# A change to a kernel

A Trainium2 kernel in raw Bass. Each change is traced through the code before it is run; then its result is given, and at the end why.

## The inputs

From the reference program:

~~~python
kernel_name = 'mk_adaln_d1_jaxref_r8_4649f5'
~~~

The reference program's inputs, by name, type and shape:

~~~text
L0_attn_x: float32 [4, 512, 256]
L0_attn_attn_norm_w: float32 [256]
L0_attn_ffn_norm_w: float32 [256]
L0_attn_w_qkv: float32 [768, 256]
L0_attn_w_o: float32 [256, 256]
L0_attn_w_up: float32 [1024, 256]
L0_attn_w_down: float32 [256, 512]
L0_ffn_Wg: float32 [704, 256]
L0_ffn_Wu: float32 [704, 256]
L0_ffn_Wd: float32 [256, 704]
L0_ffn_Wr: float32 [8, 256]
L0_ffn_Ag: float32 [8, 16, 256]
L0_ffn_Bg: float32 [8, 704, 16]
L0_ffn_Au: float32 [8, 16, 256]
L0_ffn_Bu: float32 [8, 704, 16]
L0_ffn_Ad: float32 [8, 16, 704]
L0_ffn_Bd: float32 [8, 256, 16]
L0_c: float32 [4, 256]
L0_wmod: float32 [256, 1536]
~~~

## The kernel

This version passes the check below. Parts that the changes do not touch are left out, as marked.

~~~python
from contextlib import ExitStack
import numpy as np
import concourse.bass as bass
from concourse import mybir
ALU = mybir.AluOpType
ACT = mybir.ActivationFunctionType
F32 = mybir.dt.float32
F32R = mybir.dt.float32r
BF16 = mybir.dt.bfloat16
AX_X = mybir.AxisListType.X
P = 128
B, S, D = 4, 512, 256
KT = D // P
HEADS, HD = 32, 8
# ... lines 15 to 18 left out
E, R = 8, 16
# ... lines 20 to 23 left out
GH = 4
HALF = HEADS // 2
GQ = HALF // GH
BLOCKS = S // BLOCK
# ... lines 28 to 57 left out
    for kt in range(KT):
# ... lines 59 to 89 left out
    def __init__(self, sem, per_row, before=0):
        self.sem, self.per_row, self.before = sem, per_row, before
    def count(self, row, k, ahead=0):
        return row * self.per_row + (self.before + k + ahead * self.per_row)
# ... lines 94 to 98 left out
        self.std, self.rstd, self.where = std, rstd, where
def adaln_kernel(nc, x, smalls, wmod, wsplit, wplain, consts, masks, out):
    with ExitStack() as ctx:
        def sb(name, shape, dt=F32):
            return ctx.enter_context(nc.sbuf_tensor(name, shape, dt))
        def signal(name, per_row, before=0):
# ... lines 105 to 113 left out
        mod = sb("mod", [P, 6 * KT])
        front_mod = sb("front_mod", [P, 2 * KT])
        gate_tmp = sb("gate_tmp", [P, 2 * KT * B])
        h_next = sb("h_next", [P, KT, S])
        h = sb("h", [P, KT, S])
        n_hi = sb("n_hi", [P, KT, S], F32R)
        n_lo = sb("n_lo", [P, KT, S], F32R)
        q_st = sb("q_st", [P, HEADS // GH, S], F32R)
        k_st = sb("k_st", [P, HEADS // GH, S], F32R)
        k_wide = sb("k_wide", [P, 2, GH, P], F32R)
        head_of = sb("head_of", [P, GH])
        head_sums = sb("head_sums", [P, GQ, GH])
        v_ex = sb("v_ex", [P, HALF, P // 4])
        ones_ex = sb("ones_ex", [P, GQ, P // 4])
        arena = sb("arena", [P, 10, S])
        with nc.sbuf_tensor("tile_f", [P, 16, S], F32) as tile_f:
            pass
        arena_r = sb("arena_r", [P, 16, S], F32R)
        logits = sb("logits", [P, S // P, E])
        l_max = sb("l_max", [P, S // P])
        l_sum = sb("l_sum", [P, S // P])
        l_exp = sb("l_exp", [P, S // P, E])
        rank = sb("rank", [P, S // P, E])
# ... lines 137 to 142 stand in the diff
            width = SPLIT[name][1] if name in SPLIT else KT * P
            return w_hi[:, at:at + width], w_lo[:, at:at + width]
        def plain(name):
            at, width = PLAIN[name]
            return w_plain[:, at:at + width]
        def con(name):
            at, width = CONST[name]
            return const[:, at:at + width]
        xc = arena[:, 0:2, :]
        sq = arena[:, 2:4, :]
        tile_sum = arena[:, 2, :]
# ... lines 154 to 159 left out
        hidden = arena[:, 6:10, :]
        silu_out = [arena[:, 2 + i, :] for i in range(2)]
# ... lines 162 to 168 stand in the diff
        stages = [region.rearrange("p a s -> p (a s)") for region in (
            tile_f[:, 8:12, :], tile_f[:, 12:16, :], tile_f[:, 0:4, :], arena[:, 6:10, :], arena[:, 0:4, :],
            tile_f[:, 6:8, :])]
        q_ex = [arena_r[:, 4 * i:4 * i + 4, :].rearrange("p g (h s) -> p g h s", h=GH) for i in range(2)]
        q_high, k_high = n_hi, n_lo
        rope_hl = [(arena_r[:, 8 + 2 * i, :], arena_r[:, 9 + 2 * i, :]) for i in range(4)]
        spread_t = [pair_tmp[0], pair_tmp[1], arena[:, 9, :], arena[:, 3, :]]
        lora_tmp = [tile_f[:, i, :] for i in (4, 6, 10, 11)]
# ... lines 177 to 194 left out
        front, rest = [Norm(
            [signal(f"{name}_{what}", per_row) for what, per_row in (
                ("sum_ready", 3), ("mean_ready", 1), ("centred", 1), ("sq_ready", 2), ("square_mean", 2),
                ("std_ready", 2), ("rstd_ready", 2), ("rstd_spread", 2), ("scaled", KT), ("shifted", 1),
                ("rms_normed", KT), ("n_hi_ready", inputs * KT), ("n_lo_ready", inputs * KT))],
            sb(f"{name}_std", [P, S // P]), sb(f"{name}_rstd", [P, S // P]), where)
# ... lines 201 to 205 left out
        qk_copied = signal("qk_copied", 4)
        swapped = signal("swapped", 4)
        cos_done = signal("cos_done", 4)
        sin_done = signal("sin_done", 4)
        rope_done = signal("rope_done", 4)
        rope_hi = signal("rope_hi", 4)
        rope_lo = signal("rope_lo", 4)
        stacked = [signal(f"stacked{i}", PARTS * GQ * 16) for i in range(4)]
        v_proj = signal("v_proj", 2)
# ... lines 215 to 271 left out
        slot_of = {fill: n % 3 for n, fill in enumerate(fills)}
        freed_by = {"s1": max_done, "t": max_rows, "s2": exp_done}
# ... lines 274 to 279 stand in the diff
            return bank[:, where, 0:6 * KT * B].rearrange("p (c b) -> p c b", b=B)
        def value_places():
            tile, step = P // 4, GH * P // 4 + HD
            flat = v_ex[:].rearrange("p j c -> p (j c)")
            whole = flat[:, 0:(GQ - 1) * step + (GH - 1) * tile + HD]
            return bass.AP(whole.tensor, whole.offset, [whole.ap[0], [step, GQ], [tile, GH], [1, HD]])
        def one_places():
            step = P // 4 + HD
            flat = ones_ex[:].rearrange("p g c -> p (g c)")
            whole = flat[:, 0:(GQ - 1) * step + HD]
            return bass.AP(whole.tensor, whole.offset, [whole.ap[0], [step, GQ], [1, HD]])
        def half_stacked(engine, row, half, ahead):
            for i in (2 * half, 2 * half + 1):
                engine.wait_ge(stacked[i].sem, stacked[i].count(row, PARTS * GQ * 16, ahead))
        def stack_tile(engine, row, i, ahead):
            half, is_k = i // 2, i % 2
            engine.wait_ge(rope_hi.sem, rope_hi.count(row, i + 1, ahead))
            engine.wait_ge(rope_lo.sem, rope_lo.count(row, i + 1, ahead))
            if engine is nc.gpsimd:
                nc.gpsimd.tensor_tensor(pool_mark[:], con("one"), con("one"), ALU.mult)
# ... lines 300 to 307 left out
        def _(sp):
# ... lines 309 to 322 left out
            for half in range(2):
                for hh in range(GH):
                    rows = wplain[:, at + half * D:at + (half + 1) * D].rearrange("(g h d) c -> h g d c", h=GH, d=HD)
# ... lines 326 to 335 left out
            def highs_back(i, row, ahead):
                half, is_k = i // 2, i % 2
# ... lines 338 to 364 left out
            sp.wait_ge(v_proj.sem, v_proj.count(0, 2))
# ... lines 366 to 373 left out
        def _(pool):
            def tile_sums(norm, src):
                nc.gpsimd.tensor_tensor(tile_sum, src[:, 0, :], src[:, 1, :], ALU.add).then_inc(norm.sum_ready.sem, 1)
# ... lines 377 to 387 stand in the diff
                    tile = high_back[2 * half + 1]
                    pool.wait_ge(tile.sem, tile.count(row, GQ * 16, ahead))
# ... lines 390 to 393 left out
                nc.gpsimd.tensor_tensor(k_wide[:, u % 2], k_high[:, half, blk * P:(blk + 1) * P].bitcast(F32)
                                        .unsqueeze(1).broadcast_to([P, GH, P]),
                                        head_of[:].unsqueeze(2).broadcast_to([P, GH, P]), ALU.mult)\
                    .then_inc(k_spread.sem, 1)
            def spread_queries(row, u):
                blk, half = u % BLOCKS, u // BLOCKS
                if u in (0, BLOCKS):
                    half_stacked(pool, row, half, 0)
# ... lines 402 to 404 left out
                src = q_st[0:KS, half * GQ:(half + 1) * GQ, blk * P:(blk + 1) * P].bitcast(F32)
# ... lines 406 to 411 left out
            def spread_values(row, u, ahead):
                blk, half = u % BLOCKS, u // BLOCKS
# ... lines 414 to 420 left out
                nc.gpsimd.tensor_tensor(value_places(), values,
                                        con("one").unsqueeze(2).unsqueeze(3).broadcast_to([P, GQ, GH, HD]),
                                        ALU.mult).then_inc(v_spread.sem, 1)
            def first_units(row, ahead):
                pool.wait_ge(rope_lo.sem, rope_lo.count(row, 4, ahead))
# ... lines 426 to 430 left out
            def row_steps(row, last):
# ... lines 432 to 445 left out
                        square_sums(front, row, 0 if u == 4 else 1, 1)
                square_sums(rest, row, 0, 0)
# ... lines 448 to 458 stand in the diff
            tile_sums(front, h_next)
            pool.wait_ge(front.sum_ready.sem, 1)
# ... lines 461 to 466 left out
            nc.gpsimd.memset(one_places(), 1.0).then_inc(ones_set.sem, 1)
            for n in range(2):
# ... lines 469 to 475 stand in the diff
            pool.wait_ge(heads_known.sem, 2)
            first_units(0, 0)
# ... lines 478 to 481 left out
        def _(act):
# ... lines 483 to 497 left out
            def shift(norm, row, ahead, to, src, columns):
                for t in range(KT):
                    act.wait_ge(norm.scaled.sem, norm.scaled.count(row, t + 1, ahead))
# ... lines 501 to 509 left out
            def copy_qk(row, i, ahead):
                act.wait_ge(qk_proj.sem, qk_proj.count(row, i + 1, ahead))
                if i >= 2:
                    act.wait_ge(swapped.sem, swapped.count(row, i - 1, ahead))
                    act.wait_ge(cos_done.sem, cos_done.count(row, i - 1, ahead))
                nc.scalar.copy(qk_sb[:, i % 2, :], bank[:, 3 + i % 2, :]).then_inc(qk_copied.sem, 1)
            def rope_high(row, i, ahead):
                act.wait_ge(rope_done.sem, rope_done.count(row, i + 1, ahead))
                nc.scalar.copy(rope_hl[i][0], roped[:, i % 2, :]).then_inc(rope_hi.sem, 1)
            def copy_v(row, i, ahead):
                act.wait_ge(v_proj.sem, v_proj.count(row, i + 1, ahead))
                nc.scalar.copy(arena[:, 4 + i, :], bank[:, 7 if i == 0 else 1, :]).then_inc(v_copied.sem, 1)
            def rms_highs(norm, row, ahead):
                for t in range(KT):
                    act.wait_ge(norm.rms_normed.sem, norm.rms_normed.count(row, t + 1, ahead))
                    nc.scalar.copy(n_hi[:, t, :], xc[:, t, :]).then_inc(norm.n_hi_ready.sem, 1)
            def second_norm_highs():
                for t in range(KT):
                    nc.scalar.copy(n_hi[:, t, :], xc[:, t, :]).then_inc(rest.n_hi_ready.sem, 1)
            def front_projections(row, ahead):
                rms_highs(front, row, ahead)
                copy_qk(row, 0, ahead)
                if ahead:
                    nc.scalar.preload_act_table(ACT.Sqrt)
                    act.wait_ge(rest.centred.sem, rest.centred.count(row, 1))
                    squares(rest, 1, xc)
                copy_qk(row, 1, ahead)
                rope_high(row, 0, ahead)
                copy_qk(row, 2, ahead)
                rope_high(row, 1, ahead)
                if ahead:
                    deviation(rest, row, 1, 0)
                copy_qk(row, 3, ahead)
                rope_high(row, 2, ahead)
                if ahead:
                    act.wait_ge(x2_ready.sem, x2_ready.count(row, KT))
                copy_v(row, 0, ahead)
                if ahead:
                    shift(rest, row, 0, xc, xc, mod[:, 3 * KT:4 * KT])
                    act.wait_ge(v_proj.sem, v_proj.count(row, 2, ahead))
                    second_norm_highs()
                rope_high(row, 3, ahead)
                copy_v(row, 1, ahead)
            def max_to_rows(row, u):
                blk, half = u % BLOCKS, u // BLOCKS
                act.wait_ge(max_t.sem, max_t.count(row, u + 1))
                src = slot(("t", u))[MROW:KS, 0, :].rearrange("p (g s) -> p g s", s=P)
                nc.scalar.copy(q_st[MROW:KS, half * GQ:(half + 1) * GQ, blk * P:(blk + 1) * P], src)\
                    .then_inc(max_rows.sem, 1)
            def row_steps(row, last):
                for u in range(AHEAD):
                    max_to_rows(row, u)
                for u in range(UNITS):
                    if not last and u == 5:
                        deviation(front, row, 0, 1)
                    for a in range(2):
# ... lines 566 to 569 left out
                        nc.scalar.activation(prob[a], slot(("s2", n)).rearrange("p a s -> p (a s)"),
                                             ACT.Exp, scale=SCALE).then_inc(exp_done.sem, 1)
# ... lines 572 to 590 left out
                nc.scalar.copy(mlp_rstd, bank[:, rest.where, :]).then_inc(mlp_rstd_ready.sem, 1)
# ... lines 592 to 626 left out
                    nc.scalar.copy(ff_hl[j % 4][0][0:width], pair_tmp[j % 2][0:width]).then_inc(ff_hi.sem, 1)
                def copy_pick(kind):
                    act.wait_ge(pick_t.sem, pick_t.count(row, kind + 1))
                    nc.scalar.copy(picks_t[kind], bank[:, 6 + kind % 2, :]).then_inc(pick_copied.sem, 1)
                gate_silu(0)
                act.wait_ge(rest.n_lo_ready.sem, rest.n_lo_ready.count(row, 2 * KT))
                copy_pick(0)
                copy_pick(1)
                for i in range(4):
                    if i == 2:
# ... lines 637 to 669 left out
        def _(dve):
# ... lines 671 to 674 left out
            nc.vector.memset(mod[:], 0.0).then_inc(out_ready.sem, 1)
            def head_columns():
                dve.wait_ge(const_loaded.sem, 16)
                nc.vector.tensor_reduce(head_sums[:], con("ident").rearrange("p (g h d) -> p g h d", h=GH, d=HD),
                                        AX_X, ALU.add).then_inc(heads_known.sem, 1)
# ... lines 680 to 682 left out
            def front_columns():
# ... lines 684 to 688 left out
                nc.vector.tensor_scalar(part, part, 1.0, None, ALU.add).then_inc(mod_steps.sem, 1)
                dve.wait_ge(mod_steps.sem, 2)
            def other_columns():
# ... lines 692 to 696 left out
                nc.vector.tensor_scalar(part, part, 1.0, None, ALU.add).then_inc(mod_steps.sem, 1)
                for n, c in enumerate((2, 5)):
                    part = mod_all[:, c * KT:(c + 1) * KT, :]
                    sign = gate_tmp[:, n * KT * B:(n + 1) * KT * B].rearrange("p (t b) -> p t b", b=B)
                    nc.vector.tensor_scalar(sign, part, 0.0, 2.0, ALU.is_ge, ALU.mult).then_inc(mod_steps.sem, 1)
                    dve.wait_ge(mod_steps.sem, 5 + 4 * n)
                    nc.vector.scalar_tensor_tensor(part, part, -1.0, part, ALU.mult, ALU.max).then_inc(mod_steps.sem, 1)
# ... lines 704 to 706 left out
                    nc.vector.scalar_tensor_tensor(part, sign, -1.0, part, ALU.add, ALU.mult).then_inc(mod_steps.sem, 1)
# ... lines 708 to 715 left out
            def centre(norm, row, ahead, to, src):
                dve.wait_ge(norm.mean_ready.sem, norm.mean_ready.count(row, 1, ahead))
                for t in range(KT):
                    last = nc.vector.tensor_tensor(to[:, t, :], src[:, t, :], bank[:, norm.where, :], ALU.subtract)
                last.then_inc(norm.centred.sem, 1)
            def inverse(norm, row, n, ahead):
                dve.wait_ge(norm.std_ready.sem, norm.std_ready.count(row, n + 1, ahead))
                nc.vector.reciprocal(norm.rstd[:], norm.std[:]).then_inc(norm.rstd_ready.sem, 1)
            def scale(norm, row, n, ahead, to, src, columns, done):
                dve.wait_ge(norm.rstd_spread.sem, norm.rstd_spread.count(row, n + 1, ahead))
                for t in range(KT):
                    nc.vector.scalar_tensor_tensor(to[:, t, :], src[:, t, :], columns[:, t:t + 1],
                                                   bank[:, norm.where, :], ALU.mult, ALU.mult).then_inc(done.sem, 1)
            def n_lows(norm, row, n, ahead):
                for t in range(KT):
                    dve.wait_ge(norm.n_hi_ready.sem, norm.n_hi_ready.count(row, n * KT + t + 1, ahead))
                    nc.vector.tensor_tensor(n_lo[:, t, :], xc[:, t, :], n_hi[:, t, :].bitcast(F32), ALU.subtract)\
                        .then_inc(norm.n_lo_ready.sem, 1)
# ... lines 734 to 736 left out
            def front_scale(row, ahead):
                dve.wait_ge(front_mod_ready.sem, front_mod_ready.count(row, 1, ahead))
                scale(front, row, 0, ahead, h_next, h_next, front_mod[:, KT:2 * KT], front.scaled)
            def front_rms(row, ahead):
# ... lines 741 to 781 stand in the diff
                    dve.wait_ge(max_t.sem, max_t.count(row, u))
                for a in range(2):
                    n = 2 * u + a
# ... lines 785 to 788 left out
            def row_steps(row, is_last):
                dve.wait_ge(out_ready.sem, out_ready.count(row, 0))
                nc.vector.tensor_copy(mod[:], mod_all[:, :, bass.ds(row, 1)].rearrange("p c b -> p (c b)"))\
                    .then_inc(mod_row.sem, 1)
                def normalise(u):
                    blk, half = u % BLOCKS, u // BLOCKS
# ... lines 795 to 823 left out
                for t in range(KT):
                    dve.wait_ge(o_proj.sem, o_proj.count(row, t + 1))
                    nc.vector.tensor_tensor(h[:, t, :], h[:, t, :], bank[:, t, :], ALU.add).then_inc(x1_ready.sem, 1)
# ... lines 827 to 849 left out
                if not is_last:
# ... lines 851 to 854 left out
                for t in range(KT):
                    nc.vector.scalar_tensor_tensor(x_res[:, t, :], h[:, t, :], mod[:, 2 * KT + t:2 * KT + t + 1],
                                                   x_res[:, t, :], ALU.mult, ALU.add).then_inc(residual_ready.sem, 1)
                for t in range(KT):
                    dve.wait_ge(residual_ready.sem, residual_ready.count(row, t + 1))
                    dve.wait_ge(down_ready.sem, down_ready.count(row, t + 1))
                    nc.vector.scalar_tensor_tensor(h[:, t, :], bank[:, t, :], mod[:, 2 * KT + t:2 * KT + t + 1],
                                                   mlp_rstd, ALU.mult, ALU.mult).then_inc(down_scaled.sem, 1)
                    dve.wait_ge(down_scaled.sem, down_scaled.count(row, t + 1))
                    nc.vector.tensor_tensor(h[:, t, :], h[:, t, :], x_res[:, t, :], ALU.add).then_inc(x2_ready.sem, 1)
                if is_last:
                    centre(rest, row, 0, xc, h)
                    inverse(rest, row, 1, 0)
                    scale(rest, row, 1, 0, xc, xc, mod[:, 4 * KT:5 * KT], rest.scaled)
                    n_lows(rest, row, 1, 0)
                else:
                    dve.wait_ge(front.n_lo_ready.sem, front.n_lo_ready.count(row, KT, 1))
                    front_rope(row, 1)
                steps = [0]
                def step(ins):
                    steps[0] += 1
                    ins.then_inc(l_steps.sem, 1)
                    return steps[0]
# ... lines 878 to 880 left out
                nc.vector.tensor_copy(logits[:], bank[:, 3, 0:S // P * E].rearrange("p (j e) -> p j e", e=E))\
# ... lines 882 to 884 left out
                step(nc.vector.tensor_tensor(l_exp[:], logits[:], l_max[:].unsqueeze(2).broadcast_to([P, S // P, E]),
                                             ALU.subtract))
                wide = [t.rearrange("p (j e f) -> p j e f", j=8, e=8)[:, 0:S // P] for t in pair_tmp]
                other = logits[:].unsqueeze(2).broadcast_to([P, S // P, E, E])
                own = logits[:].unsqueeze(3).broadcast_to([P, S // P, E, E])
                before = con("before").rearrange("p (e f) -> p e f", f=E).unsqueeze(1).broadcast_to([P, S // P, E, E])
                step(nc.vector.tensor_tensor(wide[0], other, own, ALU.is_gt))
                after(step(nc.vector.tensor_tensor(wide[1], other, own, ALU.is_equal)))
                after(step(nc.vector.tensor_tensor(wide[1], wide[1], before, ALU.mult)))
                after(step(nc.vector.tensor_tensor(wide[0], wide[0], wide[1], ALU.add)))
                after(step(nc.vector.tensor_reduce(rank[:], wide[0], AX_X, ALU.add)))
                dve.wait_ge(l_exp_done.sem, l_exp_done.count(row, 1))
                after(step(nc.vector.tensor_reduce(l_sum[:], l_exp[:], AX_X, ALU.add)))
                after(step(nc.vector.reciprocal(l_max[:], l_sum[:])))
                step(nc.vector.tensor_tensor(l_exp[:], l_exp[:], l_max[:].unsqueeze(2).broadcast_to([P, S // P, E]),
                                             ALU.mult))
                def spread_to(kind):
                    return spread_t[kind].rearrange("p (j e r) -> p j e r", j=S // P, r=R)
                def over_ranks(t):
                    return t.unsqueeze(3).broadcast_to([P, S // P, E, R])
                after(steps[0])
                nc.vector.tensor_scalar(pick[:, 0], rank[:], 0.0, LORA_SCALE, ALU.is_equal, ALU.mult)\
                    .then_inc(l_picks.sem, 1)
                nc.vector.tensor_scalar(pick[:, 1], rank[:], 1.0, LORA_SCALE, ALU.is_equal, ALU.mult)\
# ... lines 909 to 911 left out
                nc.vector.tensor_tensor(spread_to(1), over_ranks(pick[:, 1]), over_ranks(pick[:, 0]), ALU.subtract)\
                    .then_inc(spread.sem, 1)
                for k in range(2):
                    nc.vector.tensor_tensor(spread_to(2 + k), over_ranks(pick[:, k]), over_ranks(l_exp[:]), ALU.mult)\
                        .then_inc(spread.sem, 1)
                def lora_input(i):
                    gate_up, kind = i % 2, i // 2
                    dve.wait_ge(pick_copied.sem, pick_copied.count(row, kind + 1))
                    nc.vector.tensor_tensor(lora_tmp[i], picks_t[kind], bank[:, gate_up, :], ALU.mult)\
                        .then_inc(lora_in.sem, 1)
# ... lines 922 to 963 left out
                for k in range(2):
                    dve.wait_ge(z_ready.sem, z_ready.count(row, k + 1))
                    nc.vector.tensor_tensor(silu_out[k], picks_t[2 + k], bank[:, k, :], ALU.mult)\
                        .then_inc(z_steps.sem, 1)
                dve.wait_ge(z_steps.sem, z_steps.count(row, 2))
                nc.vector.tensor_tensor(silu_out[0], silu_out[0], silu_out[1], ALU.add).then_inc(z_steps.sem, 1)
                if not is_last:
# ... lines 971 to 973 left out
                for t in range(KT):
                    last = nc.vector.scalar_tensor_tensor(pair_tmp[t], bank[:, 6 + t, :],
                                                          mod[:, 5 * KT + t:5 * KT + t + 1], h[:, t, :],
                                                          ALU.mult, ALU.add)
                last.then_inc(out_ready.sem, 1)
            head_columns()
            centre(front, 0, 0, h_next, h_next)
            inverse(front, 0, 0, 0)
            chunk_lows(range(EARLY_CHUNKS))
            front_columns()
            front_modulation(0, 0)
            front_scale(0, 0)
            inverse(front, 0, 1, 0)
            front_rms(0, 0)
            front_rope(0, 0)
            other_columns()
            chunk_lows(range(EARLY_CHUNKS, len(CHUNKS)))
            dve.wait_ge(chunk_lo.sem, len(CHUNKS))
            unit_max(0, 0, 0)
            with dve.Fori(0, B - 1) as row:
# ... lines 994 to 996 left out
        def _(pe):
            def product(to, w, w_cols, acts, rows, start, stop):
                (wh, wl), (ah, al) = w, acts
                nc.tensor.matmul(to, wl[rows, w_cols], ah[rows], start=start, stop=False)
                nc.tensor.matmul(to, wh[rows, w_cols], al[rows], start=False, stop=False)
                return nc.tensor.matmul(to, wh[rows, w_cols], ah[rows], start=False, stop=stop)
            def normed(w, width, cols, to, tile_ready=None):
                for kt in range(KT):
                    if tile_ready is not None:
                        tile_ready(kt)
                    last = product(to, w, slice(kt * width + cols.start, kt * width + cols.stop),
                                   (n_hi[:, kt, :], n_lo[:, kt, :]), slice(0, P), kt == 0, kt == KT - 1)
                return last
            def mean(norm, row, ahead):
                pe.wait_ge(norm.sum_ready.sem, norm.sum_ready.count(row, 1 if norm is front else 2, ahead))
                nc.tensor.matmul(bank[:, norm.where, :], con("mean"), tile_sum, start=True, stop=True)\
                    .then_inc(norm.mean_ready.sem, 1)
            def mean_squares(norm, row, n, ahead):
# ... lines 1015 to 1022 stand in the diff
                for j in range(S // P):
                    last = nc.tensor.matmul(bank[:, norm.where, j * P:(j + 1) * P],
# ... lines 1025 to 1036 stand in the diff
                    pe.wait_ge(qk_copied.sem, qk_copied.count(row, i - 1, ahead))
                normed(hi_lo("qk"), 2 * D, slice(first, first + P), bank[:, 3 + i % 2, :], tile_ready)\
                    .then_inc(qk_proj.sem, 1)
            def project_v(i):
                wv = hi_lo("v")
                for blk in (2 * i, 2 * i + 1):
                    to = bank[:, 7 if i == 0 else 1, (blk % 2) * D:(blk % 2 + 1) * D]
                    for kt in range(KT):
                        rows = slice(kt * S + blk * P, kt * S + (blk + 1) * P)
                        feats = slice(kt * D, (kt + 1) * D)
                        nh = n_hi[:].rearrange("p t s -> p (t s)")[:, rows]
                        nl = n_lo[:].rearrange("p t s -> p (t s)")[:, rows]
                        nc.tensor.matmul(to, nl, wv[0][:, feats], start=kt == 0, stop=False)
                        nc.tensor.matmul(to, nh, wv[1][:, feats], start=False, stop=False)
                        last = nc.tensor.matmul(to, nh, wv[0][:, feats], start=False, stop=kt == KT - 1)
                last.then_inc(v_proj.sem, 1)
            def front_projections(row, ahead):
                def tile_ready(kt):
                    pe.wait_ge(front.n_lo_ready.sem, front.n_lo_ready.count(row, kt + 1, ahead))
                project_qk(row, 0, ahead, tile_ready)
# ... lines 1057 to 1073 stand in the diff
                if at >= 3:
                    what, k = fills[at - 3]
                    pe.wait_ge(freed_by[what].sem, freed_by[what].count(row, k + 1))
# ... lines 1077 to 1080 left out
            def scores_for_max(row, n, ahead):
                u, a = n // 2, n % 2
                blk, half = u % BLOCKS, u // BLOCKS
                if a == 0:
                    pe.wait_ge(k_spread.sem, k_spread.count(row, u + 1, ahead))
                    if u in (0, BLOCKS):
                        tile = high_back[2 * half]
# ... lines 1088 to 1091 left out
                for g in range(2):
                    rows = slice(32 * (2 * a + g), 32 * (2 * a + g) + 32)
# ... lines 1094 to 1096 left out
            def row_steps(row, is_last):
# ... lines 1098 to 1103 left out
                def shifted_scores(n):
                    u, a = n // 2, n % 2
                    blk, half = u % BLOCKS, u // BLOCKS
# ... lines 1107 to 1159 left out
                for kt in range(KT):
                    pe.wait_ge(ctx_done.sem, ctx_done.count(row, (kt + 1) * BLOCKS))
# ... lines 1162 to 1166 left out
                def mlp_input(kt):
                    pe.wait_ge(rest.n_lo_ready.sem, rest.n_lo_ready.count(row, kt + 1))
# ... lines 1169 to 1181 left out
                if not is_last:
# ... lines 1183 to 1185 left out
                for t in range(KT):
                    for m in range(MT):
                        if t == 0:
                            pe.wait_ge(hidden_done.sem, hidden_done.count(row, m + 1))
                        last = nc.tensor.matmul(bank[:, t, :], plain("down")[:, m * D + t * P:m * D + (t + 1) * P],
                                                hidden[:, m, :], start=m == 0, stop=m == MT - 1)
                    last.then_inc(down_ready.sem, 1)
                if is_last:
                    mean(rest, row, 0)
                    mean_squares(rest, row, 1, 0)
# ... lines 1196 to 1213 stand in the diff
                    at, width = FF_TILES[m]
                    if m >= 2:
                        pe.wait_ge(ff_prod.sem, ff_prod.count(row, FF_STEPS.index((m - 2, 2)) + 1))
                    if m < FT - 1:
                        for name, where in zip(("wg", "wu"), gate_banks[m % 2]):
                            last = normed(hi_lo(name), FULL, slice(at, at + width), bank[:, where, :])
                    else:
                        last = normed(hi_lo("gu_tail"), P, slice(0, P), bank[:, gate_banks[m % 2][0], :])
                    last.then_inc(gu_ready.sem, 1)
                def transposed_picks(kinds):
                    for kind in kinds:
# ... lines 1225 to 1227 left out
                        for j in range(S // P):
                            last = nc.tensor.transpose(bank[:, 6 + kind % 2, j * P:(j + 1) * P],
                                                       spread_t[kind][:, j * P:(j + 1) * P], con("ident"))
# ... lines 1231 to 1299 left out
            def modulate(columns, where):
                for c in columns:
                    for kt in range(KT):
                        last = nc.tensor.matmul(mod_ps(where)[:, c, :],
                                                wm[:, kt * 6 * D + c * P:kt * 6 * D + (c + 1) * P],
                                                act_c[:, kt * B:(kt + 1) * B], start=kt == 0, stop=kt == KT - 1)
                last.then_inc(mod_ready.sem, 1)
            pe.wait_ge(const_loaded.sem, 16)
            mean(front, 0, 0)
# ... lines 1309 to 1316 left out
            pe.wait_ge(chunk_lo.sem, 1)
            front_projections(0, 0)
# ... lines 1319 to 1325 stand in the diff
            pe.wait_ge(chunk_lo.sem, len(CHUNKS))
            pe.wait_ge(tail_stacked.sem, 4)
# ... lines 1328 to 1339 left out
def _constants():
    inv_freq = (1.0 / np.float32(10000.0) ** (np.arange(0, HD, 2, dtype=np.float32) / np.float32(HD))).astype(np.float32)
    freqs = np.outer(np.arange(S, dtype=np.float32), inv_freq).astype(np.float32)
    angle = np.concatenate([freqs, freqs], -1).astype(np.float64).T
    sign = np.where(np.arange(HD) < HD // 2, -1.0, 1.0)[:, None]
    rows = np.arange(P)
    partner = rows // HD * HD + (rows % HD + HD // 2) % HD
    swap = np.zeros((P, P))
    swap[partner, rows] = 1
# ... lines 1349 to 1354 left out
    before = np.tile((np.arange(E)[None, :] < np.arange(E)[:, None]).reshape(1, -1), (P, 1))
    parts = {"cos": np.tile(np.cos(angle), (P // HD, 1)), "sin": np.tile(np.sin(angle) * sign, (P // HD, 1)),
             "ident": np.eye(P), "mean": np.full((P, P), 1.0 / D), "swap": swap, "head": head, "before": before,
             "one": np.ones((P, 1))}
    return np.concatenate([parts[n] for n, _ in CONST_WIDTHS], 1).astype(np.float32)
def kernel(**inputs):
# ... lines 1361 to 1372 left out
    plain = {"o": _tiles(a["attn_w_o"]), "down": _tiles(a["attn_w_down"]),
# ... lines 1374 to 1395 left out
~~~

## The check

Each version is built for the chip and then run in the instruction-level simulator with its race detector on. The run must end, and the outputs must be finite and agree with the reference within bounds. A version can fail by a data race, a semaphore race, a deadlock, NaN or inf, wrong values, a read of memory that it has not written, or a refusal by the build. The simulator fills memory that was never written with NaN and refuses most reads of bytes that still belong to an earlier tile.

## Change 1, to the kernel above

~~~diff
--- before.py
+++ after.py
@@ -137,6 +137,7 @@
         pick = sb("pick", [P, 2, S // P, E])
         eps_col = sb("eps_col", [P, 1])
         pool_mark = sb("pool_mark", [P, 1])
+        dve_mark = sb("dve_mark", [P, 4])
         bank = ctx.enter_context(nc.psum_tensor("bank", [P, 8, S], F32))
         def hi_lo(name):
             at = KEPT[name]
@@ -162,7 +163,7 @@
         pair_tmp = [arena[:, 6 + i, :] for i in range(2)]
         out_tiles = arena[:, 6:8, :]
         picks_t = [arena[:, i, :] for i in (0, 1, 8, 9)]
-        qk_sb, q_cos, roped = tile_f[:, 0:2, :], tile_f[:, 2, :], tile_f[:, 4:6, :]
+        qk_sb, q_cos, roped = tile_f[:, 0:2, :], tile_f[:, 2:4, :], tile_f[:, 4:6, :]
         prob = [tile_f[:, 8 + 2 * i:10 + 2 * i, :].rearrange("p a s -> p (a s)") for i in range(2)]
         x_res = tile_f[:, 12:14, :]
         wm = arena[:, 4:10, :].rearrange("p a s -> p (a s)")
@@ -274,6 +275,8 @@
         def slot(fill):
             at = (2, 4, 0)[slot_of[fill]]
             return bank[:, at:at + 2, :]
+        def turned(i, ahead):
+            return (tile_f[:, 6:8, :] if ahead else h)[:, i % 2, :]
         def up_bank(m, part):
             return (3, 5, 0, 3)[m] + part
         def mod_ps(where):
@@ -377,11 +380,17 @@
             def square_sums(norm, row, n, ahead):
                 pool.wait_ge(norm.sq_ready.sem, norm.sq_ready.count(row, n + 1, ahead))
                 tile_sums(norm, sq)
-            def rope_cos(row, i, ahead):
+            def rope_products(row, i, ahead):
                 pool.wait_ge(qk_copied.sem, qk_copied.count(row, i + 1, ahead))
-                if i:
-                    pool.wait_ge(rope_done.sem, rope_done.count(row, i, ahead))
-                nc.gpsimd.tensor_tensor(q_cos, qk_sb[:, i % 2, :], con("cos"), ALU.mult).then_inc(cos_done.sem, 1)
+                if i >= 2:
+                    pool.wait_ge(rope_done.sem, rope_done.count(row, i - 1, ahead))
+                nc.gpsimd.tensor_tensor(q_cos[:, i % 2, :], qk_sb[:, i % 2, :], con("cos"), ALU.mult)\
+                    .then_inc(cos_done.sem, 1)
+                pool.wait_ge(swapped.sem, swapped.count(row, i + 1, ahead))
+                if i >= 2:
+                    pool.wait_ge(rope_lo.sem, rope_lo.count(row, i - 1, ahead))
+                nc.gpsimd.tensor_tensor(roped[:, i % 2, :], turned(i, ahead), con("sin"), ALU.mult)\
+                    .then_inc(sin_done.sem, 1)
             def spread_keys(row, u, ahead):
                 blk, half = u % BLOCKS, u // BLOCKS
                 if u in (0, BLOCKS):
@@ -448,11 +457,11 @@
                 pool.wait_ge(x2_ready.sem, x2_ready.count(row, KT))
                 tile_sums(rest, h)
                 if not last:
-                    rope_cos(row, 0, 1)
+                    rope_products(row, 0, 1)
                 square_sums(rest, row, 1, 0)
                 if not last:
                     for i in range(1, 4):
-                        rope_cos(row, i, 1)
+                        rope_products(row, i, 1)
                     stack_tile(nc.gpsimd, row, 3, 1)
                     first_units(row, 1)
             pool.wait_ge(x_loaded.sem, 16)
@@ -469,7 +478,7 @@
                 square_sums(front, 0, n, 0)
             pool.wait_ge(chunk_lo.sem, EARLY_CHUNKS)
             for i in range(4):
-                rope_cos(0, i, 0)
+                rope_products(0, i, 0)
             stack_tile(nc.gpsimd, 0, 3, 0)
             pool.wait_ge(ones_set.sem, 4)
             pool.wait_ge(chunk_lo.sem, len(CHUNKS))
@@ -741,41 +750,44 @@
                 dve.wait_ge(front.shifted.sem, front.shifted.count(row, 1, ahead))
                 scale(front, row, 1, ahead, xc, h_next, small[:, 0:KT], front.rms_normed)
                 n_lows(front, row, 0, ahead)
-            def rope_sin(row, i, ahead):
-                dve.wait_ge(swapped.sem, swapped.count(row, i + 1, ahead))
+            def turn_halves(row, i, ahead):
+                dve.wait_ge(qk_copied.sem, qk_copied.count(row, i + 1, ahead))
                 if i >= 2:
-                    dve.wait_ge(rope_lo.sem, rope_lo.count(row, i - 1, ahead))
-                nc.vector.tensor_tensor(roped[:, i % 2, :], bank[:, 5 + i % 2, :], con("sin"), ALU.mult)\
-                    .then_inc(sin_done.sem, 1)
+                    dve.wait_ge(sin_done.sem, sin_done.count(row, i - 1, ahead))
+                nc.vector.memset(dve_mark[:, i:i + 1], 0.0)
+                half = HD // 2
+                nc.vector.stream_shuffle(turned(i, ahead), qk_sb[:, i % 2, :],
+                                         [r // HD * HD + (r + half) % HD for r in range(32)])\
+                    .then_inc(swapped.sem, 1)
             def rope_add(row, i, ahead):
                 dve.wait_ge(cos_done.sem, cos_done.count(row, i + 1, ahead))
                 dve.wait_ge(sin_done.sem, sin_done.count(row, i + 1, ahead))
-                nc.vector.tensor_tensor(roped[:, i % 2, :], roped[:, i % 2, :], q_cos, ALU.add)\
+                nc.vector.tensor_tensor(roped[:, i % 2, :], roped[:, i % 2, :], q_cos[:, i % 2, :], ALU.add)\
                     .then_inc(rope_done.sem, 1)
             def rope_low(row, i, ahead):
                 dve.wait_ge(rope_hi.sem, rope_hi.count(row, i + 1, ahead))
                 nc.vector.tensor_tensor(rope_hl[i][1], roped[:, i % 2, :], rope_hl[i][0].bitcast(F32),
                                         ALU.subtract).then_inc(rope_lo.sem, 1)
             def front_rope(row, ahead):
+                turn_halves(row, 0, ahead)
+                turn_halves(row, 1, ahead)
                 if ahead:
                     centre(rest, row, 0, xc, h)
-                rope_sin(row, 0, ahead)
                 rope_add(row, 0, ahead)
                 rope_low(row, 0, ahead)
-                rope_sin(row, 1, ahead)
+                turn_halves(row, 2, ahead)
                 rope_add(row, 1, ahead)
                 if ahead:
                     inverse(rest, row, 1, 0)
                 rope_low(row, 1, ahead)
-                rope_sin(row, 2, ahead)
-                rope_add(row, 2, ahead)
+                turn_halves(row, 3, ahead)
                 if ahead:
                     scale(rest, row, 1, 0, xc, xc, mod[:, 4 * KT:5 * KT], rest.scaled)
+                rope_add(row, 2, ahead)
                 rope_low(row, 2, ahead)
-                rope_sin(row, 3, ahead)
-                rope_add(row, 3, ahead)
                 if ahead:
                     n_lows(rest, row, 1, 0)
+                rope_add(row, 3, ahead)
                 rope_low(row, 3, ahead)
             def unit_max(row, u, ahead):
                 if u:
@@ -1015,8 +1027,10 @@
                 sums = n + 2 if norm is front or n == 1 else 1
                 pe.wait_ge(norm.sum_ready.sem, norm.sum_ready.count(row, sums, ahead))
                 for j in range(S // P):
-                    last = nc.tensor.matmul(bank[:, norm.where, j:j + 1], tile_sum[:, j * P:(j + 1) * P],
-                                            con("mean")[:, 0:1], start=True, stop=True)
+                    for c in range(0, P, 32):
+                        last = nc.tensor.matmul(bank[c:c + 32, norm.where, j:j + 1],
+                                                tile_sum[:, j * P + c:j * P + c + 32],
+                                                con("mean")[:, 0:1], start=True, stop=True)
                 last.then_inc(norm.square_mean.sem, 1)
             def spread_rstd(norm, row, n, ahead):
                 pe.wait_ge(norm.rstd_ready.sem, norm.rstd_ready.count(row, n + 1, ahead))
@@ -1025,12 +1039,6 @@
                                             norm.rstd[:, j:j + 1].broadcast_to([P, P]), con("ident"),
                                             start=True, stop=True)
                 last.then_inc(norm.rstd_spread.sem, 1)
-            def swap(row, i, ahead):
-                pe.wait_ge(qk_copied.sem, qk_copied.count(row, i + 1, ahead))
-                if i >= 2:
-                    pe.wait_ge(sin_done.sem, sin_done.count(row, i - 1, ahead))
-                nc.tensor.matmul(bank[:, 5 + i % 2, :], con("swap"), qk_sb[:, i % 2, :], start=True, stop=True)\
-                    .then_inc(swapped.sem, 1)
             def project_qk(row, i, ahead, tile_ready=None):
                 first = (i // 2) * P + (i % 2) * D
                 if i >= 2:
@@ -1057,17 +1065,13 @@
                 project_qk(row, 1, ahead)
                 if ahead:
                     mean(rest, row, 0)
-                swap(row, 0, ahead)
                 project_qk(row, 2, ahead)
-                swap(row, 1, ahead)
                 if ahead:
                     mean_squares(rest, row, 1, 0)
                 project_qk(row, 3, ahead)
-                swap(row, 2, ahead)
                 if ahead:
                     spread_rstd(rest, row, 1, 0)
                 project_v(0)
-                swap(row, 3, ahead)
                 project_v(1)
             def fill(row, kind, n):
                 at = fills.index((kind, n))
@@ -1196,18 +1200,22 @@
                     spread_rstd(rest, row, 1, 0)
                 else:
                     front_projections(row, 1)
+                if not is_last:
+                    pe.wait_ge(qk_copied.sem, qk_copied.count(row, 4, 1))
                 pe.wait_ge(rest.shifted.sem, rest.shifted.count(row, 1))
                 for j in range(S // P):
                     for kt in range(KT):
-                        last = nc.tensor.matmul(bank[:, 3, j * E:(j + 1) * E], xc[:, kt, j * P:(j + 1) * P],
-                                                plain("r")[:, kt * E:(kt + 1) * E], start=kt == 0, stop=kt == KT - 1)
+                        for c in range(0, P, 32):
+                            last = nc.tensor.matmul(bank[c:c + 32, 3, j * E:(j + 1) * E],
+                                                    xc[:, kt, j * P + c:j * P + c + 32],
+                                                    plain("r")[:, kt * E:(kt + 1) * E],
+                                                    start=kt == 0, stop=kt == KT - 1)
                 last.then_inc(route_ready.sem, 1)
                 def ffn_input(kt):
                     pe.wait_ge(rest.n_lo_ready.sem, rest.n_lo_ready.count(row, KT + kt + 1))
                 normed(hi_lo("ag"), E * R, slice(0, E * R), bank[:, 0, :], ffn_input)
                 if not is_last:
                     pe.wait_ge(v_copied.sem, v_copied.count(row, 2, 1))
-                    pe.wait_ge(sin_done.sem, sin_done.count(row, 4, 1))
                 normed(hi_lo("au"), E * R, slice(0, E * R), bank[:, 1, :]).then_inc(lora_a.sem, 1)
                 gate_banks = [(2, 3), (4, 5)]
                 def base(m):
@@ -1319,7 +1327,7 @@
             pe.wait_ge(mask_loaded.sem, 16)
             pe.wait_ge(ones_set.sem, 4)
             pe.wait_ge(v_copied.sem, v_copied.count(0, 2))
-            pe.wait_ge(sin_done.sem, sin_done.count(0, 4))
+            pe.wait_ge(qk_copied.sem, qk_copied.count(0, 4))
             scores_for_max(0, 0, 0)
             scores_for_max(0, 1, 0)
             pe.wait_ge(plain_loaded.sem, 9 * 16)
~~~

### Trace

**Step 1. Inventory, in diff order.**
- `dve_mark` [P,4], a new SBUF tensor of 16 bytes per partition.
- `q_cos` grows from `tile_f[:, 2, :]` to `tile_f[:, 2:4, :]`.
- `turned(i, ahead)`: `tile_f[:, 6:8, :]` when ahead, else `h`, indexed by i % 2.
- Pool: `rope_cos` becomes `rope_products`, which also writes `roped` and increments `sin_done`. Its three call sites are renamed.
- DVE: `rope_sin` becomes `turn_halves`, a memset of `dve_mark` and a `stream_shuffle` incrementing `swapped`. `rope_add` reads a two-slot `q_cos`. `front_rope` is reordered.
- PE: `mean_squares` is split into four 32-column matmuls.
- PE: `swap` and its four calls are removed, with their `qk_copied` and `sin_done` waits.
- PE: a `qk_copied` wait of 4 is added before the router, whose matmuls are split by 32.
- PE: the `sin_done` wait before `au` is removed; the prologue `sin_done` wait becomes `qk_copied`.

**Step 2. Does the shuffle give the old permutation?** `_constants` has `partner = rows // HD * HD + (rows % HD + HD // 2) % HD` and `swap[partner, rows] = 1`, so out[r] = in[partner[r]]. The mask is `r // HD * HD + (r + half) % HD` for r in 0..31. For r=0 this gives 4, for r=5 it gives 8//8·8-type base 0 plus 9%8=1, and for r=31 it gives 24 + 35%8 = 27. Partner(31) = 24 + (7+4)%8 = 27. Groups of 8 never cross a 32-partition quadrant. The values match, and both operands are fp32 SBUF.

**Step 3. Operand legality of the other new accesses.** The Pool product takes `turned`, `con("sin")` and `roped`, all SBUF. The old sin product read PSUM bank 5 or 6, which Pool could not do, but no such operand remains. The PE splits put outputs at partitions 0, 32, 64 and 96, legal column tiles by the Trainium skill's TensorE page, with K still 128.

**Step 4. Does the router split break accumulation in bank 3?** For each j the order is kt=0 for c = 0, 32, 64, 96 with start, then kt=1 for the same c without it. The Trainium skill's PSUM page says a first matmul clears bits over the bank in the quadrants that it writes. The c=32 start touches quadrant 1 only, so the c=0 partial keeps its bits. Group j+1 starts only after group j has stopped. `mean_squares` uses start and stop on each matmul. Sums are preserved.

**Step 5. Prologue run (`ahead` = 0).** ACT: copy 0, copy 1, high 0, copy 2, high 1, copy 3, high 2, with no `if ahead` part. DVE: turn 0 needs `qk_copied` 1, turn 1 needs 2, and ACT reaches copy 1 with no wait on DVE in between. Pool product 0 gives `cos_done` 1 and `sin_done` 1. `rope_add(0)`, high 0 and `rope_low(0)` follow. Turn 2 needs `qk_copied` 3 and `sin_done` 1; copy 2 needs `swapped` 1 and `cos_done` 1. Turn 3 needs `qk_copied` 4 and `sin_done` 2; Pool product 1 supplies the latter from `swapped` 2. Product 3 needs `rope_done` 2 and `rope_lo` 2, both done by then. The prologue advances to four of each.

**Step 6. Buffer reuse within the four tiles.** `q_cos[:, 0]` is rewritten at i=2 after `rope_done` 1. `roped[:, 0]` is rewritten at i=2 after `rope_lo` 1, which itself follows `rope_hi` 1. `turned` slot 0 is rewritten after `sin_done` 1. `qk_sb` slot 0 is rewritten by copy 2 after `swapped` 1 and `cos_done` 1, its two readers. Each reuse has a wait.

**Step 7. Does the new `h` or `tile_f` use collide outside the rope?** `tile_f` shares its place with `arena_r`. Units 6 and 7 belong to `q_ex[1]`, and unit 6 to `lora_tmp[1]`. In a row, turn 0 follows the `down_ready` waits on DVE, so the attention matmuls are past; `lora_input` comes after `front_rope`, where `rope_add(3)` has waited for the last `sin_done`. In the prologue, which line fills `h` for row 0 is left out, so that point stays undecided.

**Step 8. Row run (`ahead` = 1, row 0): is the new DVE order compatible with ACT?** The counts are `row * per_row + k + ahead * per_row`. After the prologue `qk_copied` is 4. New `front_rope` begins:
`turn_halves(row, 0, ahead)`: waits for `qk_copied` ≥ 0+1+4 = 5.
`turn_halves(row, 1, ahead)`: waits for `qk_copied` ≥ 6.
`if ahead: centre(rest, row, 0, xc, h)`: the increment of `rest.centred`.
ACT's `front_projections(0, 1)` is unchanged: `copy_qk(row, 0, ahead)` brings `qk_copied` to 5, then `act.wait_ge(rest.centred.sem, rest.centred.count(row, 1))` waits for ≥ 1, then `squares(rest, 1, xc)`, and only then `copy_qk(row, 1, ahead)`, which would bring it to 6.
DVE thus holds at 6 before `centre`, and ACT holds at `centred` 1 before the copy giving 6.

**Step 9. Can something else satisfy either wait?** `("centred", 1)` declares one increment per row for `rest`, created with `before` = 0. The printed increments for `rest` are the `centre` in `front_rope` and the one under `if is_last`, which a looping row does not take. `front.centred` is a separate signal. `qk_copied` is incremented only in `copy_qk` on ACT. In the version before, `centre` stood first in `front_rope` and DVE met no wait on the second copy before it. Both queues are in order, so neither side can step over its wait. The cycle is independent of timing.

**Step 10. Remaining places.** Pool stops behind them: `square_sums(rest, row, 1, 0)` needs the squares ACT never issues. PE stops in `mean_squares(rest, row, 1, 0)` for the same reason, or at project 3 for `qk_copied` 6. The replaced PE wait on `qk_copied` is right for banks 3 and 4; banks 5 and 6 now have no rope reader, so the dropped `sin_done` waits lose nothing there.

**Step 11. Weighing.** The permutation, column tiles, slot reuse and prologue order all hold on the printed lines. The row body does not: DVE waits for the second q/k copy before centring, and ACT waits for centring before the second copy. This is certain in the first pipelined row, before any output is complete. The forecast is a deadlock.

Verdict before the run: it deadlocks (chance of passing: 3 in 100).

### Result

The version deadlocked.

~~~text
DeadlockException: Deadlock detected!
simulate(): machine quiescent with 47 timeline(s) still parked — deadlock:
  core 0 I-1670: parked on SemWait { wait: SyncWait { sync_type: semaphore, id: 151, ant_name: Some("qk_copied"), wait_mode: sem_ge_reg, wait_value: None, wait_reg: Some("DVE_tmp_1667") }, receive_overhead_ns: 7 }
  core 0 I-181: parked on SemWait { wait: SyncWait { sync_type: semaphore, id: 156, ant_name: Some("rope_hi"), wait_mode: sem_ge_reg, wait_value: None, wait_reg: Some("SP_tmp_178") }, receive_overhead_ns: 0 }
  core 0 I-3135: parked on SemWait { wait: SyncWait { sync_type: semaphore, id: 134, ant_name: Some("rest_sum_ready"), wait_mode: sem_ge_reg, wait_value: None, wait_reg: Some("PE_tmp_3132") }, receive_overhead_ns: 29 }
[cut]
~~~

## Trying a fix

Step 8 found it: `DVE_tmp_1667` belongs to the DVE wait on `qk_copied`, recounted as 6, held before `centre`. PE's `rest_sum_ready` wait is the third sum of step 10. `centre` must precede `turn_halves(row, 1, ahead)`; moving it there keeps the shuffle and ACT's order.

~~~diff
--- before.py
+++ after.py
@@ -771,7 +771,7 @@
             def front_rope(row, ahead):
                 turn_halves(row, 0, ahead)
-                turn_halves(row, 1, ahead)
                 if ahead:
                     centre(rest, row, 0, xc, h)
+                turn_halves(row, 1, ahead)
                 rope_add(row, 0, ahead)
                 rope_low(row, 0, ahead)
~~~

`turn_halves(row, 0, ahead)` needs only copy 5, which ACT makes before its `centred` wait. Then `centre` needs PE's mean, which follows projection 1 with no wait on the second copy. ACT can square and copy 6. Later turns, `inverse`, `scale` and `n_lows` find their signals in order. No count or space changes. The risk left is a race over `tile_f` or a bank in the row body, which the deadlock hid. Chance of passing: 83 in 100.

The patched version passed the check.

The pass confirms the cure in the simulator, race detector on; it was not run on a chip. The patch gives up only turn 1's place ahead of `centre`. "`centre` must precede" that turn is too strong: by the code, moving ACT's `copy_qk(row, 1, ahead)` before its `centred` wait would also open the cycle, though no run tested that. The pass showed none of the races the forecast feared.

## Why change 1 failed

The rule comes from the code: two in-order queues must not each hold a wait ahead of the increment that the other needs. Before the change, `centre` stood first in `front_rope`, so ACT's wait for it was always served. A chip would hang too: the Trainium skill calls the ScalarE and VectorE queues strict FIFO and lists unsatisfiable semaphore waits as a cause of hangs.

The trace in hindsight. The forecast was right. Step 8 decided it, and step 9 closed the other sources. One half-sentence in step 10 is false: PE stops "or at project 3 for `qk_copied` 6". `mean_squares(rest, row, 1, 0)` stands before `project_qk(row, 3, ahead)` and wants `rest_sum_ready` 3, so project 3 is not reached. Step 2 also has a slip for r=5: the base is 5//8·8 = 0, while the `8//8·8` written there is 8; the mask value 0 + 9%8 = 1 is right, so the step's conclusion stands. Step 7 left open row 0's filling of `h`, because those lines are left out. The deadlock did not settle it; the patched version still turns into `h` with `ahead` 0, and it passed with the race detector on.

To carry over. When a change makes one in-order engine wait earlier on another engine's step, list what that other engine must wait for before the step, directly or through a third engine, and check that every part of it that the first engine supplies stands ahead of the new wait, in the pipelined row as well as in the prologue.
